# A change to a kernel

A Trainium2 kernel in raw Bass. Each change is traced through the code before it is run; then its result is given, and at the end why.

## The inputs

From the reference program:

~~~python
kernel_name = 'mk_audio_tower_d1_tok_audfeat512_r4_ddf76b'
~~~

The reference program's inputs, by name, type and shape:

~~~text
x: float32 [128, 750, 64]
L0_tok_w_off: float32 [32, 64, 16]
L0_tok_b_off: float32 [32]
L0_tok_w_def: float32 [128, 64, 16]
L0_tok_b_def: float32 [128]
L0_tok_cls_token: float32 [1, 1, 128]
L0_attn_Wq: float32 [128, 128]
L0_attn_Wk: float32 [128, 128]
L0_attn_Wv: float32 [128, 128]
L0_attn_W1: float32 [16, 256]
L0_attn_b1: float32 [16]
L0_attn_W2: float32 [1, 16]
L0_attn_b2: float32 [1]
L0_ffn_gate_w: float32 [8, 128]
L0_ffn_w1: float32 [8, 128, 128]
L0_ffn_b1: float32 [8, 128]
L0_ffn_w2: float32 [8, 128, 128]
L0_ffn_b2: float32 [8, 128]
L0_ffn_sw1: float32 [128, 128]
L0_ffn_sb1: float32 [128]
L0_ffn_sw2: float32 [128, 128]
L0_ffn_sb2: float32 [128]
~~~

## The kernel

This version passes the check below. Parts that the changes do not touch are left out, as marked.

~~~python
import concourse.bass as bass
from concourse import mybir
from contextlib import ExitStack
B, L, C = 128, 750, 64
K = 16
W = L // K
D = 128
S = W + 1
NB = 8
GB = 6
UNITS = B // NB
FULLER = (0, 4, 8, 12)
LP = 768
WP = LP // K
NG = 4
BP = NB // 2
GP = GB // 2
WG = WP // 16
NBLK = BP * WG
GBLK = GP * WG
XCOLS = 32 * NBLK
GCOLS = 32 * GBLK
TOK = GCOLS + 2 * W
COLS = NB * S
# ... lines 25 to 30 stand in the diff
RN = COLS // RT
OBLK = -(-COLS // 32)
OLAST = COLS - 32 * (OBLK - 1)
QG = 6
QH = 4 * QG
EPS = 1e-5
# ... lines 37 to 51 stand in the diff
    "tensor": {"n0": 2, "m0": 1},
    "vector": {"n0": 2, "g0": -1, "n1": 2, "m1": 1, "r7": 0, "g1": -1, "r8": 0, "m2": 1, "g2": -1, "m3": 1, "g3": -1, "m4": 1, "r10": 0, "g4": -1, "r11": 0, "n2": 2, "r12": 0, "r6": 0, "c0": 2, "c1": 2, "c2": 2, "r13": 0},
    "scalar": {"m0": 1, "r6": 0},
    "sync": {"e0": 1, "e1": 1, "e2": 1},
}
ORDER = {
    "tensor": ("gc fs m1 r7 n1 g0 f0 r8 ds m2 r9 f1 m3 n2 g1 r10 m4 f2 n3 d0 g2 m5 m51 f3 n4 m52 d1 r11 n5 f4 g3 "
               "d2 f5 g4 r12 d3 n6 n7 f6 g5 b3 d4 g6 f7 a3 d5 g7 a4 d6 d7 d8 m0 n0").split(),
    "scalar": ("k0 gc fs r7 k1 f0 k2 r9 f1 m3 k3 k4 m41 m4 k5 f2 k6 m5 m51 k7 k8 f3 k9 m52 f4 k10 k11 f5 h0 r12 "
# ... lines 61 to 66 left out
def wait(eng, sem, n):
    if isinstance(n, int) and n <= 0:
        return
    eng.wait_ge(sem, n)
class Chain:
    def __init__(self, eng, sem):
        self.eng, self.sem, self.n = eng, sem, 0
    def __call__(self, ins):
        ins.then_inc(self.sem, 1)
        self.n += 1
        self.eng.wait_ge(self.sem, self.n)
def audio_tower(nc, x, consts, rows, pw, pwx, est, out):
# ... lines 79 to 81 left out
    with ctx:
        def sb(name, shape, dt=fp32):
            return ctx.enter_context(nc.sbuf_tensor(name, shape, dt))
        def sem(name):
            return ctx.enter_context(nc.semaphore(name))
# ... lines 87 to 90 left out
        cs = {name: staged[name] if name in staged else sb("c_" + name, shape) for name, shape in CONSTS}
        ident, center = cs["ident"], cs["center"]
        wof = cs["wof"][:, :].rearrange("p (k o) -> p k o", o=32)
        wdef = cs["wdef"][:, :].rearrange("p (k d) -> p k d", d=D)
        w1e = cs["w1e"][:, :].rearrange("p (e f) -> p e f", f=128)
        w2e = cs["w2e"][:, :].rearrange("p (e f) -> p e f", f=128)
        base = cs["base"][:, :].rearrange("p (t n) -> p t n", n=4)
# ... lines 98 to 100 left out
        b2s = sb("b2s", [72, 128], bf16)
        spread = sb("spread", [128, 128])
        mean1 = sb("mean1", [128, 1])
        tables = sb("tables", [128, 1])
        scoreB = sb("scoreB", [128, 128])
        w1pad = sb("w1pad", [128, 2, 2, 32])
        w2blk = sb("w2blk", [128, 32])
        pe_b = sb("pe_b", [128, S])
        cls_pe = sb("cls_pe", [128, 1])
# ... lines 110 to 118 stand in the diff
        rowb = sb("rowb", [128, GBLK])
        idx = [sb(f"idx{p}", [128, GBLK * 4], i32) for p in range(2)]
        G = [sb(f"G{p}", [128, GBLK * 4, 2 * C]) for p in range(2)]
        VAL = sb("VAL", [128, WG * 4, C])
        VT = sb("VT", [128, KP, GCOLS + 2 * W])
        PXB = [sb(f"PXB{p}", [128, NG * WP * 8]) for p in range(2)]
        WYB = [sb(f"WYB{p}", [128, WP * 8]) for p in range(2)]
        XN = [sb(f"XN{p}", [128, 2, CH * C]) for p in range(2)]
        HT = [sb(f"HT{p}", [128, CH // 2, NG, HW]) for p in range(2)]
# ... lines 128 to 133 left out
        XNE = sb("XNE", [128, 2, CH * C])
        PXE = sb("PXE", [128, NG * WP * 8])
# ... lines 136 to 170 left out
        bank = [ctx.enter_context(nc.psum_tensor(f"bank{i}", [128, 512], fp32)) for i in range(8)]
        bank3b = bank[3][:, :].bitcast(bf16)
        awp = bank[1][:, 384:384 + GBLK * 8].rearrange("p (k s) -> p k s", s=2)
        HCB, LNB = (6, 5), (7, 5)
        def cols(t):
            return bank[t][:, 0:COLS]
        const_in, zeroed, psum_zeroed, setup_psum, setup_mats, dve_consts = (
            sem(n) for n in ("const_in", "zeroed", "psum_zeroed", "setup_psum", "setup_mats", "dve_consts"))
        pwx_out, xnx_in, pxx_in, wyx_in = (sem(n) for n in ("pwx_out", "xnx_in", "pxx_in", "wyx_in"))
        blk_in, lneg_in = sem("blk_in"), sem("lneg_in")
        ident_in, first_in = sem("ident_in"), sem("first_in")
        est_full, est_ready, est_out, est_in = sem("est_full"), sem("est_ready"), sem("est_out"), sem("est_in")
        x_in = [sem(f"x_in{j}") for j in range(BP)]
        gathered = [[sem(f"gathered{p}{j}") for j in range(GP)] for p in range(2)]
        xn_in, px_in, wy_in, out_done = ([sem(f"{n}{p}") for p in range(2)] for n in ("xn_in", "px_in", "wy_in", "out_done"))
        pw_out = sem("pw_out")
# ... lines 187 to 192 stand in the diff
        abs_ready, hat_ready, dense_full, dense_read = (
            sem(n) for n in ("abs_ready", "hat_ready", "dense_full", "dense_read"))
        hc_full, sq_ready, hc_ready, var_full, diag_ready, rstd_full, z_ready = (
            [sem(f"{n}{i}") for i in range(2)] for n in ("hc_full", "sq_ready", "hc_ready", "var_full", "diag_ready", "rstd_full", "z_ready"))
        hqk_full, y_full, y_ready, v_full, v_ready, add_ready, th_ready = (
            sem(n) for n in ("hqk_full", "y_full", "y_ready", "v_full", "v_ready", "add_ready", "th_ready"))
        s_full, sc_ready, exp_ready, p_ready, pt_full, pt_ready, av_full, h1_ready = (
            sem(n) for n in ("s_full", "sc_ready", "exp_ready", "p_ready", "pt_full",
                             "pt_ready", "av_full", "h1_ready"))
        gl_full, lg_ready, gexp_ready, c_ready, ct_full, ct_ready = (
            sem(n) for n in ("gl_full", "lg_ready", "gexp_ready", "c_ready", "ct_full", "ct_ready"))
        up_full, he_ready, cb_full, ge_ready, down_done, yacc_full, h2_ready, outs_ready = (
            sem(n) for n in ("up_full", "he_ready", "cb_full", "ge_ready", "down_done", "yacc_full", "h2_ready",
                             "outs_ready"))
        passed = sem("passed")
        dve_chain, act_chain = sem("dve_chain"), sem("act_chain")
        def load_first(eng, parts):
            for bp in parts:
                src = x[bass.ds(2 * bp, 2), :].rearrange("b (t w g n) -> g w b t n", t=WG, w=16, g=NG)
                for g in range(NG):
                    eng.dma_start(xt[32 * g:32 * g + 32, WG * bp:WG * bp + WG, :], src[g]).then_inc(x_in[bp], 16)
        def fuller_before(u):
            return sum(f < u for f in FULLER)
        def dense_before(u):
            return 2 * u + 2 * fuller_before(u)
        def later(u):
            return WG if u == 0 else 0
        def steps(engine, pieces, first, last):
            for s in range(first, last):
# ... lines 222 to 227 left out
        def _(sp):
            def load_x(m, h):
                u = 2 * m + h
                for bp in range(BP):
                    if not (isinstance(m, int) and u == 0):
                        sp.wait_ge(x_turned, 4 * (u - 1) + bp + 1)
                    src = x[bass.ds(NB * u + 2 * bp, 2), :].rearrange(
                        "b (t w g n) -> g w b t n", t=WG, w=16, g=NG)
                    for g in range(NG):
                        sp.dma_start(xt[32 * g:32 * g + 32, WG * bp:WG * bp + WG, :], src[g]).then_inc(x_in[bp], 16)
            def next_x(m, h):
                if not (isinstance(m, int) and 2 * m + h < 1):
                    load_x(m, h)
# ... lines 241 to 266 stand in the diff
                    wy = pwx[v:v + 1, 0].rearrange("a (g n) -> g a n", g=NG)
                    for g in range(NG):
                        sp.dma_start(WYE[32 * g:32 * g + 32, :], wy[g].broadcast_to([32, WP * 8])).then_inc(wyx_in, 16)
            def load_rows(m, h):
                u = 2 * m + h
                if not (isinstance(m, int) and m == 0):
                    sp.wait_ge(dense_read, dense_before(u - 1))
                sp.dma_start(XN[h][:, :, :], x[bass.ds(NB * u + GB, 2), :].rearrange(
                    "b (p n) -> p b n", p=128)).then_inc(xn_in[h], 16)
                if u in FULLER:
                    v = fuller_before(u)
                    if v:
                        sp.wait_ge(dense_read, dense_before(FULLER[v - 1] + 1))
                    sp.dma_start(XNE[:, :, :], x[NB * u + GB - 2:NB * u + GB, :].rearrange(
                        "b (p n) -> p b n", p=128)).then_inc(xnx_in, 16)
            def write_estimate(a):
                def piece(m, h):
                    u = 2 * m + h
                    sp.wait_ge(est_ready, 2 * u + a + 1)
                    dst = est[bass.ds(u, 1), a].rearrange("u g p k -> p (u g) k")
                    sp.dma_start(dst, EST[0:128:4, a, :].rearrange("p (g k) -> p g k", k=S)).then_inc(est_out, 16)
                return piece
            def read_estimate(m, h):
                u = 2 * m + h
                src = est[bass.ds(u, 1)].rearrange("u a g (j b) k -> (u a g j) (b k)", j=4)
                sp.wait_ge(est_out, 2 * 16 * (u + 1))
                sp.dma_start(SC[:, :, 0:S], src[0:S, 0:COLS].rearrange("q (b k) -> q b k", k=S)).then_inc(est_in, 16)
            def store(m, h):
                u = 2 * m + h
                sp.wait_ge(outs_ready, u + 1)
                dst = out[bass.ds(COLS * u, 32 * (OBLK - 1)), :].rearrange("(k i) (g j) -> g i k j", i=32, g=4)
                end = out[bass.ds(COLS * u + 32 * (OBLK - 1), OLAST), :].rearrange("i (g j) -> g i j", g=4)
                for g in range(4):
                    sp.dma_start(dst[g], OUTS[h][32 * g:32 * g + 32, 0:OBLK - 1, :]).then_inc(out_done[h], 16)
                    sp.dma_start(end[g], OUTS[h][32 * g:32 * g + OLAST, OBLK - 1, :]).then_inc(out_done[h], 16)
            load_first(sp, (0, 2))
            for name, _s in CONSTS[NFIRST:NFIRST + 1]:
                sp.dma_start(cs[name][:, :], consts[name]).then_inc(lneg_in, 16)
# ... lines 305 to 307 left out
            for h in range(2):
                sp.wait_ge(out_done[h], 8 * 16 * UNITS // 2)
        @block.gpsimd
        def _(pool):
            for name, _s in CONSTS[1:NFIRST]:
                pool.dma_start(cs[name][:, :], consts[name]).then_inc(first_in, 16)
            pool.dma_start(ident[:, :], consts["ident"]).then_inc(ident_in, 16)
# ... lines 315 to 323 left out
            def gathers(m, h):
                u = 2 * m + h
                for bp in range(GP - 1 if u in FULLER else GP):
                    if u == 0 and bp == 0:
                        pool.wait_ge(idx_first, 1)
                    else:
                        pool.wait_ge(idx_ready, u + 1)
                    if not (isinstance(m, int) and m == 0):
                        pool.wait_ge(g_free, GP * u - 5 + bp)
                    pool.sem_inc(passed, 1)
                    for k in range(4 * WG):
                        col = 4 * WG * bp + k
                        pool.indirect_dma_start(
                            out=G[h][:, col, :], out_offset=None, in_=x.rearrange("b (l c) -> (b l) c", c=C),
                            in_offset=bass.IndirectOffsetOnAxis(ap=idx[h][:, col:col + 1], axis=0),
                        ).then_inc(gathered[h][bp], 16)
            for u in range(UNITS):
                gathers(u // 2, u % 2)
        @block.scalar
        def _(act):
            chain = Chain(act, act_chain)
            load_first(act, (1, 3))
            def offsets_out(m, h):
# ... lines 347 to 352 stand in the diff
                act.wait_ge(off_first, 1)
                act.activation(off4[:, 0:32 * WG], bank[5][:, 0:32 * WG], ACT.Identity,
                               bias=cs["boff"][:, 0:1]).then_inc(off_first_ready, 1)
# ... lines 356 to 368 stand in the diff
                e = e01[h][:, :, :, :].rearrange("p t n s -> p (t n s)")
                act.activation(e, e, ACT.Relu, bias=1.0, scale=-1.0).then_inc(e_ready, 1)
            def hats(b, half):
                def distances(m, h):
                    u = 2 * m + h
                    if b >= 2 and u not in FULLER:
                        return
                    n = 2 * (dense_before(u) + b) + half
                    src, bb = (PXB[h][:, :], b) if b < 2 else (PXE[:, :], b - 2)
                    if b == 0 and half == 0:
                        act.wait_ge(px_in[h], 16 * (m + 1))
                    if b == 2 and half == 0:
# ... lines 381 to 388 stand in the diff
                    if b >= 2 and u not in FULLER:
                        return
                    act.wait_ge(abs_ready, 3 * (2 * (dense_before(u) + b) + half + 1))
                    rows_ = HT[half][:, :, :, :].rearrange("p c g n -> p (c g n)")
                    act.activation(rows_, rows_, ACT.Relu, bias=1.0, scale=-1.0).then_inc(hat_ready, 1)
                return distances, values
            def squares(ln):
                def piece(m, h):
# ... lines 397 to 400 left out
            def value_rows(m, h):
                u = 2 * m + h
                act.wait_ge(v_full, u + 1)
                wait(act, av_full, u)
                act.activation(V[:, :, :], bank[7][:, :].rearrange("p (b n) -> p b n", n=128), ACT.Copy).then_inc(v_ready, 1)
            def hidden_tanh(u, half):
                act.wait_ge(add_ready, 2 * u + half + 1)
                q0, q1 = (0, QH) if half == 0 else (QH, S)
# ... lines 409 to 418 left out
            def estimates(a):
                def piece(m, h):
                    act.wait_ge(est_full, 2 * (2 * m + h) + a + 1)
                    act.activation(EST[:, a, :], bank[7][:, 0:QG * S], ACT.Copy).then_inc(est_ready, 1)
                return piece
            def m6(m, h):
                act.wait_ge(sc_ready, 2 * m + h + 1)
                for b in range(NB):
                    ins = act.activation(SC[:, b, 0:S], SC[:, b, 0:S], ACT.Exp, bias=smx[:, b:b + 1],
# ... lines 428 to 442 left out
            def shared_hidden(m, h):
                u = 2 * m + h
                act.wait_ge(up_full, 9 * u + 1)
                wait(act, outs_ready, u)
                act.activation(HS[:, 0:COLS], cols(2), ACT.Relu, bias=cs["fb1"][:, E:E + 1]).then_inc(he_ready, 1)
            def hidden(e):
                def piece(m, h):
                    u = 2 * m + h
                    act.wait_ge(up_full, 9 * u + e + 2)
                    wait(act, ge_ready, 8 * u + e - 3)
                    act.activation(HE[e % 4][:, :], cols(2), ACT.Relu, bias=cs["fb1"][:, e:e + 1]).then_inc(he_ready, 1)
# ... lines 454 to 461 left out
            pieces.update({f"{'hkkk'[b]}{4 * max(b - 1, 0) + 2 * half + i}": hats(b, half)[i]
                           for b in range(4) for half in range(2) for i in range(2)})
# ... lines 464 to 466 left out
            for name, _s in CONSTS[NFIRST + 1:]:
                act.dma_start(cs[name][:, :], consts[name]).then_inc(const_in, 16)
# ... lines 469 to 474 left out
            act.activation(scoreB[:, :], bank[2][:, 0:128], ACT.Copy, scale=float(D) ** -0.5).then_inc(setup_mats, 1)
            act.wait_ge(zeroed, 9)
            for qk in range(2):
                for par in range(2):
                    act.activation(w1pad[:, qk, par, H * par:H * par + H], bank[3 + qk][:, 0:H], ACT.Copy).then_inc(setup_mats, 1)
            steps("scalar", pieces, 0, UNITS + 2)
        @block.vector
        def _(dve):
            chain = Chain(dve, dve_chain)
            for b in range(8):
                dve.memset(bank[b][:, :], 0.0).then_inc(psum_zeroed, 1)
            dve.wait_ge(first_in, 16 * (NFIRST - 1))
            chain(dve.tensor_copy(rowb[:, :], cs["rowbase"][:, :]))
            dve.wait_ge(psum_zeroed, 8)
            def turn_x(bp):
                def piece(m, h):
                    u = 2 * m + h
                    dve.wait_ge(x_in[bp], 16 * NG * (u + 1))
                    if bp == 0:
                        wait(dve, off_full, u)
                    dve.transpose(XT[:, :, 96 * bp:96 * bp + 96].rearrange("p q (t i) -> p t q i", i=32),
                                  xt[:, WG * bp:WG * bp + WG, :].rearrange("p t (q i) -> p t q i", i=32)).then_inc(x_turned, 1)
                return piece
            def stage_a(m, h):
                u = 2 * m + h
                dve.wait_ge(ot_full, u + 1)
                wait(dve, nw_abs, u)
# ... lines 502 to 516 stand in the diff
                dve.tensor_tensor(idx[h][:, 4 * a:4 * z].rearrange("p (t n) -> p t n", n=4), rrg,
                                  rowb[:, a:z].unsqueeze(2).broadcast_to([128, z - a, 4]), ALU.add).then_inc(placed, 1)
                wait(dve, e_abs, 2 * u)
                ins = dve.scalar_tensor_tensor(rest[:, a:z, :], rrg, ROUND, pxg, ALU.subtract, ALU.subtract)
                if rested:
                    ins.then_inc(rested, 1)
                else:
                    chain(ins)
            def first_places():
                dve.wait_ge(ot_first, 1)
                dve.transpose(offT[:, 0:WG, :].rearrange("p t r -> p (t r)"), bank[5][:, 0:32 * WG]).then_inc(ot_first_read, 1)
                dve.wait_ge(ot_first_read, 1)
                places(0, 0, WG, idx_first, None)
            def rstd(ln):
                def piece(m, h):
                    dve.wait_ge(var_full[ln], 2 * m + h + 1)
                    chain(dve.tensor_scalar(var[:, :], bank[LNB[ln]][0:RT, COLS:COLS + RN], EPS, None, ALU.add))
                    chain(dve.tensor_scalar(ishift[:, :], var[:, :].bitcast(i32), 1, None, ALU.logical_shift_right))
                    chain(dve.tensor_scalar(ry[:, :].bitcast(i32), ishift[:, :], -1.0, float(0x5F1FFFF9), ALU.mult, ALU.add))
                    chain(dve.scalar_tensor_tensor(nt_[:, :], ry[:, :], -0.703952253, ry[:, :], ALU.mult, ALU.mult))
                    chain(dve.tensor_tensor(nt_[:, :], nt_[:, :], var[:, :], ALU.mult))
                    chain(dve.scalar_tensor_tensor(ry[:, :], nt_[:, :], 1.68191391, ry[:, :], ALU.add, ALU.mult))
                    chain(dve.tensor_tensor(nt_[:, :], ry[:, :], ry[:, :], ALU.mult))
                    chain(dve.tensor_tensor(nt_[:, :], nt_[:, :], var[:, :], ALU.mult))
                    chain(dve.scalar_tensor_tensor(nt_[:, :], nt_[:, :], -10.0 / 3.0, nt_[:, :], ALU.add, ALU.mult))
                    chain(dve.scalar_tensor_tensor(ry[:, :], nt_[:, :], 5.0, ry[:, :], ALU.add, ALU.mult))
                    dve.tensor_tensor(diag[ln][:, :, :], ident[0:RT, 0:RT].unsqueeze(1).broadcast_to([RT, RN, RT]),
                                      ry[:, :].unsqueeze(2).broadcast_to([RT, RN, RT]), ALU.mult).then_inc(diag_ready[ln], 1)
                return piece
            def normalize(ln):
                def piece(m, h):
                    dve.wait_ge(rstd_full[ln], 2 * m + h + 1)
                    dve.wait_ge(hc_ready[ln], 2 * m + h + 1)
                    if ln:
                        dve.tensor_tensor(Z2[h][:, :], HC[1], cols(5), ALU.mult).then_inc(z_ready[1], 1)
                    else:
                        dve.tensor_tensor(Z[:, :, 0:S], HC[0].rearrange("p (b s) -> p b s", b=NB),
                                          cols(7).rearrange("p (b s) -> p b s", b=NB), ALU.mult).then_inc(z_ready[0], 1)
                return piece
            def combine(bp):
                def piece(m, h):
                    u = 2 * m + h
                    if bp == GP - 1 and u in FULLER:
                        return
# ... lines 561 to 567 stand in the diff
                    n = 4 * WG
                    pairs = G[h][:, k0:k0 + n, :].rearrange("p k (s c) -> p k s c", s=2)
                    chain(dve.tensor_tensor(pairs, pairs, awp[:, k0:k0 + n, :].unsqueeze(3).broadcast_to([128, n, 2, C]), ALU.mult))
                    dve.tensor_tensor(VAL[:, :, :], pairs[:, :, 0, :], pairs[:, :, 1, :], ALU.add).then_inc(g_free, 1)
                    dve.wait_ge(g_free, GP * u + bp + 1)
                    if bp == 0:
                        wait(dve, tok_full, u)
                    dve.transpose(VT[:, :, 96 * bp:96 * bp + 96].rearrange("p q (t i) -> p t q i", i=32),
                                  VAL[:, :, :].rearrange("p (t n) (c i) -> p t (n c) i", t=WG, i=32)).then_inc(vt_ready, 1)
                return piece
            def dense_out(b):
                def piece(m, h):
                    u = 2 * m + h
# ... lines 581 to 587 stand in the diff
                        src = WYB[h][:, :]
                    else:
                        dve.wait_ge(wyx_in, 16 * NG * (fuller_before(u) + 1))
# ... lines 591 to 597 stand in the diff
                    if b == 3:
                        dve.wait_ge(dense_read, dense_before(u + 1))
                        dve.sem_inc(g_free, 1)
                        dve.sem_inc(vt_ready, 1)
                return piece
            def b3(m, h):
                dve.wait_ge(tok_full, 2 * m + h + 1)
                got = bank[0][:, 0:GCOLS].rearrange("p (a w i) -> p a i w", a=GP, i=2)
                dst = h0[h][:, 0:GB, 1:S].rearrange("p (a i) w -> p a i w", i=2)
                for a in range(GP):
                    dve.tensor_tensor(dst[:, a], got[:, a, :, 0:W], pe_b[:, 1:S].unsqueeze(1).broadcast_to([128, 2, W]), ALU.add)
                dve.tensor_tensor(h0[h][:, GB:NB, 1:S], bank[0][:, GCOLS:TOK].rearrange("p (b w) -> p b w", b=2),
                                  pe_b[:, 1:S].unsqueeze(1).broadcast_to([128, 2, W]), ALU.add).then_inc(h0_ready, 1)
            def m3(m, h):
                dve.wait_ge(hqk_full, 2 * m + h + 1)
                chain(dve.tensor_scalar(hq[:, :], bank[6][:, 0:S], cs["b1h"][:, 0:1], None, ALU.add))
                pair_sums(0)
            def pair_sums(half):
                q0, q1 = (0, QH) if half == 0 else (QH, S)
                dve.tensor_tensor(TH[:, q0:q1, :], hq[:, q0:q1].unsqueeze(2).broadcast_to([128, q1 - q0, S]),
                                  bank[6][:, S:2 * S].unsqueeze(1).broadcast_to([128, q1 - q0, S]), ALU.add).then_inc(add_ready, 1)
            def m4(m, h):
                pair_sums(1)
            def m6(m, h):
                dve.wait_ge(s_full, 2 * m + h + 1)
                sc = bank[6][0:S, 0:COLS].rearrange("p (b s) -> p b s", b=NB)
                dve.wait_ge(est_in, 16 * (2 * m + h + 1))
                chain(dve.scalar_tensor_tensor(SC[:, :, 0:S], sc, cs["b2col"][0:S, 0:1], SC[:, :, 0:S], ALU.add, ALU.add))
                dve.tensor_reduce(smx[:, :], SC[:, :, 0:S], AX.X, ALU.max, negate=True).then_inc(sc_ready, 1)
            def m7(m, h):
                dve.wait_ge(exp_ready, 2 * m + h + 1)
                chain(dve.reciprocal(sinv[:, :], ssum[:, :]))
                dve.tensor_tensor(SC[:, :, 0:S], SC[:, :, 0:S], sinv[:, :].unsqueeze(2).broadcast_to([S, NB, S]),
                                  ALU.mult).then_inc(p_ready, 1)
            def m8(m, h):
                dve.wait_ge(av_full, 2 * m + h + 1)
                dve.tensor_tensor(h1[h][:, :], cols(5), h0[h][:, :, :].rearrange("p b s -> p (b s)"), ALU.add).then_inc(h1_ready, 1)
            def m12(m, h):
                u = 2 * m + h
                dve.wait_ge(gl_full, u + 1)
                glv = bank[5][0:RT, 0:RN * E].rearrange("p (t e) -> p t e", e=E)
                chain(dve.reduce_max(gmx[:, :], glv, AX.X))
                dve.tensor_tensor(lg[:, :, :], glv, gmx[:, :].unsqueeze(2).broadcast_to([RT, RN, E]),
# ... lines 641 to 649 left out
            def m14(m, h):
# ... lines 651 to 657 left out
                wait(dve, ct_full, 2 * m + h)
# ... lines 659 to 664 left out
            def weighted(e):
                def piece(m, h):
# ... lines 667 to 669 left out
                    wait(dve, down_done, 9 * u + e - (2 if e >= 4 else 3))
                    dve.tensor_tensor(GE[e % 4][:, :], HE[e % 4][:, :], cols(3), ALU.mult).then_inc(ge_ready, 1)
                return piece
            def d8(m, h):
                dve.wait_ge(yacc_full, 2 * m + h + 1)
                dve.scalar_tensor_tensor(h2[:, 0:COLS], cols(4), cs["sb2"][:, 0:1], h1[h][:, :], ALU.add, ALU.add).then_inc(h2_ready, 1)
# ... lines 676 to 694 left out
            dve.tensor_copy(identb[:, :], ident[:, :]).then_inc(dve_consts, 1)
            dve.wait_ge(const_in, 16 * (len(CONSTS) - NFIRST - 1))
            dve.tensor_copy(selb[:, :, :].rearrange("p e n -> p (e n)"), cs["sel"][:, :]).then_inc(dve_consts, 1)
            dve.tensor_scalar(pe_b[:, :], cs["peT"][:, :], cs["bdef"][:, 0:1], None, ALU.add).then_inc(dve_consts, 1)
            dve.tensor_tensor(cls_pe[:, :], cs["cls"][:, :], cs["peT"][:, 0:1], ALU.add).then_inc(dve_consts, 1)
            chain(dve.tensor_copy(b2t[0][:, :], cs["b2rep"][:, :]))
            chain(dve.tensor_tensor(b2r, cs["b2rep"][:, :], b2t[0][:, :], ALU.subtract))
            chain(dve.tensor_copy(b2t[1][:, :], b2r))
            chain(dve.tensor_tensor(b2t[2][:, :], b2r, b2t[1][:, :], ALU.subtract))
            chain(dve.tensor_scalar(b2r, b2t[0][:, :], cs["b2mask"][:, 0:1], None, ALU.mult))
            for i in range(1, 3):
                ins = dve.scalar_tensor_tensor(b2r if i == 1 else b2s[:, :], b2t[i][:, :], cs["b2mask"][:, i:i + 1], b2r,
                                               ALU.mult, ALU.add)
# ... lines 708 to 711 left out
            chain(dve.tensor_scalar(least[:, :], cs["tri"][0:RT, :], -TINY, TINY, ALU.mult, ALU.add))
            for p in range(2):
                chain(dve.tensor_copy(h0[p][:, :, 0:1], cls_pe[:, :].unsqueeze(1).broadcast_to([128, NB, 1])))
# ... lines 715 to 717 left out
        def _(pe):
            def b3(m, h):
                u = 2 * m + h
                if u == 0:
                    pe.wait_ge(const_in, 16 * (len(CONSTS) - NFIRST - 1))
                pe.wait_ge(vt_ready, GP * (u + 1))
                pe.wait_ge(dense_read, dense_before(u + 1))
                for q in range(KP):
                    mm = pe.matmul(bank[0][:, 0:TOK], wdef[:, q, :], VT[:, q, :], start=(q == 0), stop=(q == KP - 1))
                mm.then_inc(tok_full, 1)
            def a3(m, h):
                u = 2 * m + h
                if isinstance(m, int) and u < 2:
                    wait(pe, ot_read, u)
                else:
                    pe.wait_ge(h0_ready, u - 1)
                pe.wait_ge(x_turned, 4 * (u + 1))
                offsets(bank[0], 32 * later(u), XCOLS).then_inc(off_full, 1)
            def offsets(psum, c, z):
                for r in range(2):
                    for g in range(4):
                        q = 4 * r + g
                        mm = pe.matmul(psum[32 * g:32 * g + 32, c:z], wof[:, q, :], XT[:, q, c:z],
                                       start=(r == 0), stop=(r == 1), skip_group_check=True)
                return mm
            def a4(m, h):
# ... lines 744 to 746 left out
                pe.matmul(bank[0][:, c:XCOLS], cs["selm"][:, :], off4[:, c:XCOLS], start=True, stop=True).then_inc(ot_full, 1)
            def first_places():
                pe.wait_ge(x_turned, 1)
                offsets(bank[5], 0, 32 * WG).then_inc(off_first, 1)
                pe.wait_ge(off_first_ready, 1)
                pe.matmul(bank[5][:, 0:32 * WG], cs["selm"][:, :], off4[:, 0:32 * WG], start=True, stop=True).then_inc(ot_first, 1)
            def dense(b, half):
                def piece(m, h):
                    u = 2 * m + h
                    if b >= 2 and u not in FULLER:
                        return
                    rows_, bb = (XN[h], b) if b < 2 else (XNE, b - 2)
                    if half == 0:
                        if b:
                            pe.wait_ge(dense_read, dense_before(u) + b)
                        elif u >= UNITS - 1:
                            pe.wait_ge(h0_ready, u)
                        else:
                            pe.wait_ge(ot_read, u + 2)
                        if b < 2:
                            pe.wait_ge(xn_in[h], 16 * (m + 1))
                        else:
                            pe.wait_ge(xnx_in, 16 * (fuller_before(u) + 1))
                    pe.wait_ge(hat_ready, 2 * (dense_before(u) + b) + half + 1)
                    for c in range(2):
                        for k in range(CH // 2):
                            ch = CH // 2 * half + k
                            for g in range(NG):
                                mm = pe.matmul(bank[0][32 * g:32 * g + 32, HW * c:HW * c + HW],
                                               rows_[:, bb, C * ch + 32 * c:C * ch + 32 * c + 32], HT[half][:, k, g, :],
# ... lines 777 to 779 left out
            def centered(ln):
                def piece(m, h):
                    u = 2 * m + h
                    if ln:
                        pe.wait_ge(h1_ready, u + 1)
                        src = h1[h][:, :]
                    else:
                        wait(pe, sc_ready, u)
                        pe.wait_ge(h0_ready, u + 1)
                        src = h0[h][:, :, :].rearrange("p b s -> p (b s)")
                    pe.matmul(cols(HCB[ln]), center[:, :], src, start=True, stop=True).then_inc(hc_full[ln], 1)
                return piece
            def variance(ln):
                def piece(m, h):
# ... lines 794 to 796 left out
                    else:
                        wait(pe, est_ready, 2 * u)
                    pe.wait_ge(sq_ready[ln], u + 1)
                    for t in range(RN):
                        mm = pe.matmul(bank[LNB[ln]][0:RT, COLS + t:COLS + t + 1], SQ[ln][:, RT * t:RT * t + RT], mean1[:, :],
# ... lines 802 to 847 left out
            def m7(m, h):
                pe.wait_ge(p_ready, 2 * m + h + 1)
                wait(pe, lg_ready, 2 * m + h)
# ... lines 851 to 867 left out
            def gc(m, h):
                u = 2 * m + h
                pe.wait_ge(c_ready, u + 1)
                wait(pe, ge_ready, 8 * u)
# ... lines 872 to 875 left out
            def up(e):
                def piece(m, h):
                    u = 2 * m + h
                    if e == E:
                        wait(pe, he_ready, 9 * u)
# ... lines 881 to 893 left out
            def down(e):
                def piece(m, h):
                    u = 2 * m + h
                    if e == E:
                        pe.wait_ge(he_ready, 9 * u + 1)
                        wait(pe, h2_ready, u)
# ... lines 900 to 906 left out
            pieces = {"m0": centered(0), "m1": variance(0), "m2": spread_rstd(0), "m3": m3, "m4": values, "m5": m5,
                      "m51": estimate(0), "m52": estimate(1), "r7": m7, "r8": m8, "r9": centered(1), "r10": variance(1),
                      "r11": spread_rstd(1), "r12": m12,
                      "gc": gc, "fs": up(E), "ds": down(E), "d8": d8, "b3": b3, "a3": a3, "a4": a4}
            pieces.update({f"n{2 * b + half}": dense(b, half) for b in range(4) for half in range(2)})
# ... lines 912 to 914 left out
            pe.wait_ge(first_in, 16 * (NFIRST - 1))
# ... lines 916 to 921 left out
            pe.wait_ge(const_in, 16 * (len(CONSTS) - NFIRST - 1))
# ... lines 923 to 925 left out
            pe.matmul(bank[2][:, 0:128], cs["wq"][:, :], cs["wk"][:, :], start=True, stop=True).then_inc(setup_psum, 1)
            pe.matmul(bank[3][:, 0:H], cs["wq"][:, :], cs["w1qT"][:, :], start=True, stop=True).then_inc(setup_psum, 1)
            pe.matmul(bank[4][:, 0:H], cs["wk"][:, :], cs["w1kT"][:, :], start=True, stop=True).then_inc(setup_psum, 1)
            pe.wait_ge(setup_mats, 5)
            steps("tensor", pieces, 0, UNITS + 2)
def kernel(**inputs):
    import numpy as np
    import concourse.bacc as bacc
    from concourse.bass_utils import run_bass_kernel_spmd
    f = np.float32
    a = {n: np.asarray(v) for n, v in inputs.items()}
    p = np.arange(128)
    def taps(w):
        o = w.shape[0]
        return w.reshape(o, 2, 32, NG, 4).transpose(3, 2, 4, 1, 0).reshape(128, KP * o)
    pos = np.arange(S, dtype=f)[:, None]
    div = np.exp(np.arange(0, D, 2, dtype=f) * f(-np.log(10000.0) / D))
    pe = np.zeros((S, D), f)
    pe[:, 0::2] = np.sin(pos * div)
    pe[:, 1::2] = np.cos(pos * div)
    g, i = p // 32, p % 32
# ... lines 947 to 956 stand in the diff
            selm[:, r // 4, 4 * gg + r % 4, gg, r] = 1
    sel = np.zeros((3, 3, E, E, 128), f)
    for e in range(E):
        sel[:, 0, e, e] = 1
    xp = np.zeros((B, LP, C), f)
    xp[:, 0:L] = a["x"]
# ... lines 963 to 969 stand in the diff
        "w1qT": W1[:, :D].T, "w1kT": W1[:, D:].T, "b1h": np.tile(a["L0_attn_b1"], NB)[:, None],
        "gwT": a["L0_ffn_gate_w"].T, "tri": np.broadcast_to(np.tril(np.ones((E, E), f), -1).reshape(1, 64), (128, 64)),
        "w1e": np.concatenate([a["L0_ffn_w1"], a["L0_ffn_sw1"][None]]).transpose(1, 0, 2).reshape(128, 9 * 128),
        "w2e": np.concatenate([a["L0_ffn_w2"], a["L0_ffn_sw2"][None]]).transpose(1, 0, 2).reshape(128, 9 * 128),
        "fb1": np.concatenate([a["L0_ffn_b1"], a["L0_ffn_sb1"][None]]).T, "sel": sel.reshape(72, E * 128),
        "b2col": np.broadcast_to(a["L0_attn_b2"], (128, 1)), "b2rep": np.tile(a["L0_ffn_b2"], (9, 1)),
        "b2mask": np.repeat(np.tile(np.eye(3, dtype=f), (3, 1)), E, 0), "sb2": a["L0_ffn_sb2"][:, None],
        "w2col": a["L0_attn_W2"].T, "x": xp.reshape(B, LP * C),
# ... lines 978 to 980 left out
    for name, v in host.items():
        v = np.ascontiguousarray(v)
# ... lines 983 to 985 left out
    pw = nc.dram_tensor("pw", (UNITS, 2, NG * WP * 8), mybir.dt.float32, kind="Internal").ap()
    est = nc.dram_tensor("est", (UNITS, 2, QG, 32, S), mybir.dt.float32, kind="Internal").ap()
    pwx = nc.dram_tensor("pwx", (len(FULLER), 2, NG * WP * 8), mybir.dt.float32, kind="Internal").ap()
    audio_tower(nc, aps["x"], aps, aps, pw, pwx, est, out)
    r = run_bass_kernel_spmd(nc, [arrays], core_ids=[0])
    return r.results[0]["out_0"].reshape(B, S, D)
~~~

## The check

Each version is built for the chip and then run in the instruction-level simulator with its race detector on. The run must end, and the outputs must be finite and agree with the reference within bounds. A version can fail by a data race, a semaphore race, a deadlock, NaN or inf, wrong values, a read of memory that it has not written, or a refusal by the build. The simulator fills memory that was never written with NaN and refuses most reads of bytes that still belong to an earlier tile.

## Change 1, to the kernel above

~~~diff
--- before.py
+++ after.py
@@ -25,6 +25,7 @@
 KP = K // 2
 CH = LP // 128
 HW = W * NG
+RCOLS = 32 * WG
 H = 16
 E = 8
 RT = 94
@@ -37,15 +38,15 @@
 ROUND = 8388608.0
 TINY = 2.0 ** -126
 CONSTS = [
-    ("ident", [128, 128]), ("wof", [128, KP * 32]), ("selm", [128, 128]), ("base", [128, NBLK * 4]),
-    ("boff", [128, 1]), ("rowbase", [128, GBLK]),
+    ("ident", [128, 128]), ("wof", [128, KP * 32]), ("selm", [128, 128]), ("base", [128, GBLK * 4]),
+    ("boff", [128, 1]), ("rowbase", [128, GBLK]), ("rowadd", [128, RCOLS]),
     ("lneg", [128, CH]), ("wdef", [128, KP * D]), ("bdef", [128, 1]), ("cls", [128, 1]),
     ("peT", [128, S]), ("center", [128, 128]), ("wq", [128, 128]), ("wk", [128, 128]), ("wvT", [128, 128]),
     ("w1qT", [128, H]), ("w1kT", [128, H]), ("b1h", [128, 1]), ("gwT", [128, E]), ("tri", [128, E * E]),
     ("w1e", [128, 9 * 128]), ("w2e", [128, 9 * 128]), ("fb1", [128, 9]), ("sel", [72, E * 128]), ("b2col", [128, 1]),
     ("b2rep", [72, 128]), ("b2mask", [72, 3]), ("sb2", [128, 1]),
 ]
-NFIRST = 6
+NFIRST = 7
 AHEAD = {"m": 0, "e": 0, "r": -1, "f": -2, "g": -2, "d": -2, "c": 1, "b": 1, "n": 1, "h": 2, "k": 1, "a": 3, "p": 3,
          "q": 3, "y": 3, "t": 4, "x": 4}
 SHIFTED = {
@@ -110,9 +111,10 @@
         xt = sb("xt", [128, NBLK, 4 * C])
         XT = sb("XT", [128, KP, XCOLS])
         off4 = sb("off4", [128, XCOLS])
+        rowx, roww = (off4[:, 2 * RCOLS * i:2 * RCOLS * i + 2 * RCOLS].rearrange("p (e c) -> p e c", c=RCOLS) for i in range(2))
         offT = sb("offT", [128, NBLK, 32])
-        px = sb("px", [128, NBLK, 4])
-        nw = [sb(f"nw{p}", [128, NBLK, 4]) for p in range(2)]
+        px = sb("px", [128, GBLK, 4])
+        nw = [sb(f"nw{p}", [128, GBLK, 4]) for p in range(2)]
         rest = sb("rest", [128, GBLK, 4])
         rr = sb("rr", [128, GBLK, 4])
         e01 = [sb(f"e01{p}", [128, GBLK, 4, 2]) for p in range(2)]
@@ -187,6 +189,7 @@
         x_turned, off_full, off_ready, ot_full, ot_read, idx_ready, pw_ready, rest_ready, e_ready = (
             sem(n) for n in ("x_turned", "off_full", "off_ready", "ot_full", "ot_read", "idx_ready", "pw_ready", "rest_ready", "e_ready"))
         nw_abs, e_abs = sem("nw_abs"), sem("e_abs")
+        rowx_ready, roww_abs = sem("rowx_ready"), sem("roww_abs")
         off_first, off_first_ready, ot_first, ot_first_read, idx_first = (
             sem(n) for n in ("off_first", "off_first_ready", "ot_first", "ot_first_read", "idx_first"))
         g_free, vt_ready, tok_full, h0_ready = (sem(n) for n in ("g_free", "vt_ready", "tok_full", "h0_ready"))
@@ -241,26 +244,28 @@
             def write_positions(m, h):
                 u = 2 * m + h
                 sp.wait_ge(pw_ready, u + 1)
-                for r, t in ((1, px[:, GBLK:NBLK, :]), (0, nw[h][:, GBLK:NBLK, :])):
-                    dst = pw[bass.ds(u, 1), r].rearrange("a (g t i n) -> t (a g) i n", g=NG, t=WG, i=32)
-                    for wg in range(WG):
-                        sp.dma_start(dst[wg], t[:, wg, :]).then_inc(pw_out, 16)
+                for r, t in ((1, rowx), (0, roww)):
+                    dst = pw[bass.ds(u, 1), r].rearrange("a (g n c) -> g (a n) c", g=NG, n=4)
+                    for g in range(NG):
+                        q = 32 * g + 4 * r
+                        sp.dma_start(dst[g], t[q:q + 4, 1, :]).then_inc(pw_out, 16)
                 if u in FULLER:
                     v = fuller_before(u)
-                    for r, t in ((1, px[:, GBLK - WG:GBLK, :]), (0, nw[h][:, GBLK - WG:GBLK, :])):
-                        dst = pwx[v:v + 1, r].rearrange("a (g t i n) -> t (a g) i n", g=NG, t=WG, i=32)
-                        for wg in range(WG):
-                            sp.dma_start(dst[wg], t[:, wg, :]).then_inc(pwx_out, 16)
+                    for r, t in ((1, rowx), (0, roww)):
+                        dst = pwx[v:v + 1, r].rearrange("a (g n c) -> g (a n) c", g=NG, n=4)
+                        for g in range(NG):
+                            q = 32 * g + 4 * r
+                            sp.dma_start(dst[g], t[q:q + 4, 0, :]).then_inc(pwx_out, 16)
             def spread_positions(m, h):
                 u = 2 * m + h
-                sp.wait_ge(pw_out, 6 * 16 * (u + 1))
+                sp.wait_ge(pw_out, 8 * 16 * (u + 1))
                 sp.dma_start(PXB[h][:, :], pw[bass.ds(u, 1), 1].broadcast_to([128, NG * WP * 8])).then_inc(px_in[h], 16)
                 wy = pw[bass.ds(u, 1), 0].rearrange("a (g n) -> g a n", g=NG)
                 for g in range(NG):
                     sp.dma_start(WYB[h][32 * g:32 * g + 32, :], wy[g].broadcast_to([32, WP * 8])).then_inc(wy_in[h], 16)
                 if u in FULLER:
                     v = fuller_before(u)
-                    sp.wait_ge(pwx_out, 6 * 16 * (v + 1))
+                    sp.wait_ge(pwx_out, 8 * 16 * (v + 1))
                     if v:
                         sp.wait_ge(dense_read, dense_before(FULLER[v - 1] + 1))
                     sp.dma_start(PXE[:, :], pwx[v:v + 1, 1].broadcast_to([128, NG * WP * 8])).then_inc(pxx_in, 16)
@@ -347,6 +352,8 @@
                 u = 2 * m + h
                 wait(act, ot_full, u)
                 act.wait_ge(off_full, u + 1)
+                wait(act, pw_out, 8 * 16 * u)
+                wait(act, pwx_out, 8 * 16 * fuller_before(u))
                 c = 32 * later(u)
                 act.activation(off4[:, c:XCOLS], bank[0][:, c:XCOLS], ACT.Identity, bias=cs["boff"][:, 0:1]).then_inc(off_ready, 1)
             def first_offsets_out():
@@ -356,13 +363,17 @@
             def row_hats(m, h):
                 u = 2 * m + h
                 act.wait_ge(ot_read, u + 1)
-                if not (isinstance(m, int) and u < 2):
-                    act.wait_ge(pw_out, 6 * 16 * (u - 1))
-                    wait(act, pwx_out, 6 * 16 * fuller_before(u - 1))
-                act.activation(nw[h][:, :, :], offT[:, :, 0:4], ACT.Abs).then_inc(nw_abs, 1)
+                act.activation(nw[h][:, :, :], offT[:, 0:GBLK, 0:4], ACT.Abs).then_inc(nw_abs, 1)
                 act.wait_ge(nw_abs, u + 1)
                 act.wait_ge(rest_ready, u + 1)
-                act.activation(nw[h][:, :, :], nw[h][:, :, :], ACT.Relu, bias=1.0, scale=-1.0).then_inc(pw_ready, 1)
+                act.activation(nw[h][:, :, :], nw[h][:, :, :], ACT.Relu, bias=1.0, scale=-1.0)
+                first = 0 if u in FULLER else 1
+                act.wait_ge(rowx_ready, u + 1)
+                wait(act, pw_out, 8 * 16 * u)
+                wait(act, pwx_out, 8 * 16 * fuller_before(u))
+                act.activation(roww[:, first:2, :], rowx[:, first:2, :], ACT.Abs).then_inc(roww_abs, 1)
+                act.wait_ge(roww_abs, u + 1)
+                act.activation(roww[:, first:2, :], roww[:, first:2, :], ACT.Relu, bias=1.0, scale=-1.0).then_inc(pw_ready, 1)
                 for i in range(2):
                     act.activation(e01[h][:, :, :, i], rest[:, :, :], ACT.Abs, bias=float(i)).then_inc(e_abs, 1)
                 act.wait_ge(e_abs, 2 * u + 2)
@@ -381,8 +392,8 @@
                         act.wait_ge(pxx_in, 16 * (fuller_before(u) + 1))
                     wait(act, dense_full, n - 1)
                     for c in range(CH // 2):
-                        act.activation(HT[half][:, c, :, :].rearrange("p g (w n) -> p g w n", n=4),
-                                       src.rearrange("p (g w i n) -> p i g w n", g=NG, i=2, n=4)[:, bb, :, 0:W, :],
+                        act.activation(HT[half][:, c, :, :].rearrange("p g (n w) -> p g n w", n=4),
+                                       src.rearrange("p (g n w i) -> p i g n w", g=NG, n=4, i=2)[:, bb, :, :, 0:W],
                                        ACT.Abs, bias=cs["lneg"][:, 3 * half + c:3 * half + c + 1]).then_inc(abs_ready, 1)
                 def values(m, h):
                     u = 2 * m + h
@@ -502,15 +513,19 @@
                 a = later(u)
                 dve.transpose(offT[:, a:NBLK, :].rearrange("p t r -> p (t r)"), bank[0][:, 32 * a:XCOLS]).then_inc(ot_read, 1)
                 dve.wait_ge(ot_read, u + 1)
-                wait(dve, pw_out, 6 * 16 * u)
-                wait(dve, pwx_out, 6 * 16 * fuller_before(u))
-                places(u, a, NBLK, idx_ready, rest_ready)
+                places(u, a, GBLK, idx_ready, rest_ready)
+                first = 0 if u in FULLER else 1
+                wait(dve, pw_out, 8 * 16 * u)
+                wait(dve, pwx_out, 8 * 16 * fuller_before(u))
+                dve.tensor_tensor(rowx[:, first:2, :],
+                                  bank[0][:, XCOLS - RCOLS * (2 - first):XCOLS].rearrange("p (e c) -> p e c", c=RCOLS),
+                                  cs["rowadd"][:, :].unsqueeze(1).broadcast_to([128, 2 - first, RCOLS]),
+                                  ALU.add).then_inc(rowx_ready, 1)
                 dve.wait_ge(idx_ready, u + 1)
                 chain(dve.tensor_scalar(rowb[:, :], rowb[:, :], float(NB * LP), None, ALU.add))
             def places(u, a, z, placed, rested):
                 h = u % 2
                 chain(dve.tensor_tensor(px[:, a:z, :], offT[:, a:z, 4:8], base[:, a:z, :], ALU.add))
-                z = min(z, GBLK)
                 pxg, rrg = px[:, a:z, :], rr[:, a:z, :]
                 chain(dve.tensor_scalar(rrg, pxg, -0.5, 0.0, ALU.add, ALU.max))
                 chain(dve.tensor_scalar(rrg, rrg, float(L - 2), ROUND, ALU.min, ALU.add))
@@ -561,7 +576,7 @@
                     if bp == 0:
                         dve.wait_ge(e_ready, u + 1)
                         chain(dve.tensor_tensor(awp.rearrange("p (t n) s -> p t n s", n=4), e01[h][:, :, :, :],
-                                                nw[h][:, 0:GBLK, :].unsqueeze(3).broadcast_to([128, GBLK, 4, 2]), ALU.mult))
+                                                nw[h][:, :, :].unsqueeze(3).broadcast_to([128, GBLK, 4, 2]), ALU.mult))
                     skipped = sum(f <= u and f % 2 == h for f in FULLER) if bp == GP - 1 else 0
                     dve.wait_ge(gathered[h][bp], 16 * 4 * WG * (m + 1 - skipped))
                     k0 = 4 * WG * bp
@@ -581,7 +596,7 @@
                     if b >= 2 and u not in FULLER:
                         return
                     dve.wait_ge(dense_full, 2 * (dense_before(u) + b + 1))
-                    got = bank[0][:, 0:2 * HW].rearrange("p (c w n) -> p c n w", c=2, n=4)
+                    got = bank[0][:, 0:2 * HW].rearrange("p (c n w) -> p c n w", c=2, n=4)
                     if b < 2:
                         dve.wait_ge(wy_in[h], 16 * NG * (m + 1))
                         dst = VT[:, :, GCOLS + W * b:GCOLS + W * b + W].rearrange("p (n c) w -> p c n w", c=2)
@@ -591,7 +606,7 @@
                         dst = VT[:, :, GCOLS - 96:GCOLS].rearrange("p (n c) (w i) -> p c n i w", c=2, i=2)[:, :, :, b - 2, 0:W]
                         src = WYE[:, :]
                     wait(dve, tok_full, u)
-                    wy = src.rearrange("p (w i n) -> p i n w", i=2, n=4)[:, b % 2, :, 0:W]
+                    wy = src.rearrange("p (n w i) -> p i n w", n=4, i=2)[:, b % 2, :, 0:W]
                     for c in range(2):
                         ins = dve.tensor_tensor(dst[:, c], got[:, c], wy, ALU.mult)
                     ins.then_inc(dense_read, 1)
@@ -947,10 +962,13 @@
     dydx = np.r_[np.arange(0, 32, 2), np.arange(1, 32, 2)]
     boff = a["L0_tok_b_off"][dydx]
     tap = 4 * g[:, None] + np.arange(4)[None, :]
-    word = (np.arange(NBLK) % WG)[None, :] * 16 + (i // 2)[:, None]
+    word = (np.arange(GBLK) % WG)[None, :] * 16 + (i // 2)[:, None]
     base = (word[:, :, None] * K + tap[:, None, :]).astype(f)
     boff1 = np.concatenate([boff, np.zeros(96, f)])[:, None]
     rowbase = ((np.arange(GBLK) // WG * 2)[None, :] + (i % 2)[:, None]) * LP - ROUND
+    rowadd = np.zeros((NG, 32, RCOLS), f)
+    rowadd[:, 4:8] = (K * (np.arange(RCOLS) // 2))[None, None, :] + 4 * np.arange(NG)[:, None, None] + np.arange(4)[None, :, None]
+    rowadd = rowadd.reshape(128, RCOLS)
     selm = np.zeros((4, 2, K, NG, 32), f)
     for gg in range(NG):
         for r in range(8):
@@ -963,7 +981,7 @@
     W1 = a["L0_attn_W1"]
     host = {
         "ident": np.eye(128, dtype=f), "wof": taps(a["L0_tok_w_off"][dydx]), "selm": selm.reshape(128, 128),
-        "base": base.reshape(128, NBLK * 4), "boff": boff1, "rowbase": rowbase.astype(f),
+        "base": base.reshape(128, GBLK * 4), "boff": boff1, "rowbase": rowbase.astype(f), "rowadd": rowadd,
         "lneg": -(CH * p[:, None] + np.arange(CH)[None, :]).astype(f), "wdef": taps(a["L0_tok_w_def"]),
         "bdef": a["L0_tok_b_def"][:, None], "cls": a["L0_tok_cls_token"].reshape(128, 1), "peT": pe.T,
         "center": (np.eye(128) - 1.0 / D).astype(f), "wq": a["L0_attn_Wq"], "wk": a["L0_attn_Wk"], "wvT": a["L0_attn_Wv"].T,
~~~

### Trace

1. Hunks in order.
   - `RCOLS = 32 * WG` = 96.
   - CONSTS: `base` shrinks to GBLK*4, `rowadd` [128,96] is added, `NFIRST` becomes 7.
   - `rowx`, `roww` are views of `off4`; `px` and `nw` shrink to GBLK.
   - Semaphores `rowx_ready` and `roww_abs` are new.
   - SP: `write_positions` sends 4-partition rows; counts go from 6 to 8 DMAs.
   - ACT: `offsets_out` waits on `pw_out`/`pwx_out`; `row_hats` builds `roww`; hats read (g n w i).
   - DVE: `stage_a` reads `bank[0]` a second time into `rowx`; `places` stops at GBLK; `combine` and `dense_out` views change.
   - Host: `word`, `base`, `rowadd`.

2. Sizes. W=46, WP=48, WG=3, BP=4, GP=3, NBLK=12, GBLK=9, XCOLS=384. `rowx` is `off4[:, 0:192]` as [128,2,96] and `roww` is `off4[:, 192:384]`; both fit. The tensors' own sizes grow by 384 for `rowadd`, less 48 each for `base`, `px` and two `nw`: +192 bytes per partition, alignment aside. The total cannot be formed and the growth is small.

3. Constants. Pool loads `CONSTS[1:NFIRST]`, now six DMAs, 96 on `first_in`; DVE waits `16 * (NFIRST - 1)` = 96 before anything, so `rowadd` is there. `CONSTS[NFIRST:NFIRST + 1]` is still `lneg`, and `const_in` uses `len(CONSTS) - NFIRST - 1`, unchanged in value. This closes.

4. Values. `selm` puts dy of tap 4g+n on partition 32g+n and dx on 32g+4+n. A column within a pair is c = 32t+i, with word 16t+i//2 and batch i%2, so c = 2w+b. `rowadd[:, 4:8]` is 16*(c//2)+4g+n, equal to the old `base`. For u=0 `first`=0, and the PSUM slice is 192:384, pairs 2 and 3; for u=1 it is 288:384, landing in e=1. The DMA of e=1 goes to `pw`, e=0 to `pwx`: these match the old GBLK:NBLK and GBLK-WG:GBLK. Partitions 32g and 32g+4 are picked for r=0 and r=1. DRAM has 4*4*96 = 1536 = NG*WP*8 elements. Source and destination are both [4,96].

5. Consumers. Hats read "(g n w i)" with n stride 96 and w stride 2, and write (n w) into 184 columns. The matmul keeps that order, so `got` as "(c n w)" is right. `WYB` per g has 384 = 4*48*2. `dst` in both branches is [n, w]. Values agree.

6. Does `off4` lose data? `rowx(u)` is written after `ot_full` u+1, so PE's a4(u) has read `off4`. `offsets_out(u+1)` waits `pw_out` 128*(u+1) and `pwx_out` 128*fuller_before(u+1): all DMAs of unit u have read the rows. For u=1 that is 128 and 128. ACT's own readings are covered by `pw_ready`, which SP waits for before it sends those DMAs, and so by the `pw_out` wait. `roww` is written after `rowx_ready`, itself after `ot_full`. Closed.

7. The removed `pw_out` waits in `row_hats` guarded `nw` against the DMA; SP no longer reads `nw`. The removed `pw_ready` on the `nw` Relu was SP's only; DVE reads `nw` after `e_ready`, which follows it on ACT. `offT` is protected by `wait(dve, nw_abs, u)`. `roww` Abs to Relu has `roww_abs`.

8. Semaphore counts. Units cannot overlap on `pw_out`: `roww(u+1)` waits 128*(u+1) before `pw_ready` rises. Wait values are whole totals; the last is 2048 after unit 15. Closed.

9. Deadlock. `offsets_out(u)` now needs `write_positions(u-1)`, which needs `pw_ready` u from ACT's previous unit. DVE's `rowx(u)` needs the same. ACT's `rowx_ready` wait needs only DVE work before its own `idx_ready` wait. SP's order is left out; no printed line closes a cycle.

10. The second read of `bank[0]`. `ot_read` is incremented by the transpose, the first DVE instruction of `stage_a`. Afterwards come the `places` chain and then the read of `bank[0][:, XCOLS - RCOLS * (2 - first):XCOLS]`, which raises only `rowx_ready`. Who may write `bank[0]` meanwhile?

11. Writer one: `dense(0, 0)` of unit v waits `pe.wait_ge(ot_read, u + 2)`, that is, the transpose of unit v+1. It then writes columns 0:184 and 184:368. The `rowx` read of v+1 is at 288:384, or 192:384. For v=4: PE waits `ot_read` 6, raised by stage_a(5)'s transpose, while `rowx(5)` is still some six or more DVE instructions away. Columns 288:368 are common, and it is the same bank and quadrants. The Trainium skill's page on PSUM says an engine's write against another's read on one bank and quadrant is a collision even at different columns.

12. Does another wait of n0 order it? `xn_in` 16*(m+1) comes from `load_rows`, gated from unit 2 on by `dense_read` of the units up to v-2: no. `hat_ready` 2*dense_before(v)+1 comes from ACT's hats of unit v, which need `px_in` of unit v, hence `pw_out` of v, not `rowx_ready` of v+1. It would order if ACT issued `row_hats(v+1)` before those hats' values. In the printed part of the scalar order h0 stands after f5 and before the cut; the positions of h1 and `row_hats` are left out. PE's d6 and d7 precede n0 and wait for DVE's weighting; whether that comes after `stage_a` is left out too.

13. Writer two: a3 of u=1 waits `wait(pe, ot_read, u)` = 1 and `x_turned` 8, then writes `bank[0][:, 0:384]`. `rowx(0)` reads 192:384 after `ot_read` 1. `x_turned` 8 comes from `turn_x` of unit 1, which waits only `off_full` 1; its place against stage_a(0) on DVE is left out. From unit 2 on, a3 waits `h0_ready`, a later event on that bank.

14. No hunk touches PE: its release of `bank[0]` remains the transpose's semaphore, which used to be DVE's last read of that bank. `rowx_ready` is waited on by ACT alone. Both explicit `ot_read` waits suggest that the other waits did not already imply the order, though the unseen piece order could supply it.

15. Weighing: layouts, constants, `off4` reuse and counts close. The open fault is the late `bank[0]` read against PE's dense or offsets matmuls, which only unseen engine order could cover. The forecast is a data race on PSUM bank 0; wrong values would be secondary.

Verdict before the run: it fails with a data race (chance of passing: 36 in 100).

### Result

The version failed with a data race.

~~~text
PsumBankConflict: PSUM bank conflict (core 0): DVE READ(bank0) and the earlier PE WRITE(bank0) both use PSUM bank 0, partitions 0-31, and nothing orders them: the earlier instruction is PE instruction #40 and engine DVE is only synchronized with PE instructions through #27.
Prior Instruction I-7838 :  PE Matmult out=[dt.float32@bank0_set+184:[[512, 32], [1, 184]]] in=[dt.float32@HT0_set:[[2208, 128], [1, 184]], dt.float32@XN0_set+32:[[768, 128], [1, 32]]] start_tensor_calc=False stop_tensor_calc=False tile_size=(128, 32) tile_position=(0, 0) 
Current Instruction I-4594 : DVE TensorTensor wait:S[pwx_out]>=128 out=[dt.float32@off4_set+96:[[384, 128], [1, 96]]] in=[dt.float32@bank0_set+288:[[512, 128], [1, 96]], dt.float32@c_rowadd_set:[[96, 128], [1, 96]]] op=AluOpType.add  update:S[rowx_ready]++1
~~~

## Trying a fix

Steps 10 and 11 found this: PE instruction #40 (I-7838, columns from 184, `XN0`, `HT0`) is `dense(0, 0)`, and DVE's I-4594 (columns from 288) is the `rowx` read. PE is to wait on `rowx_ready`; step 13's a3 waits on `ot_read` in the same way and is changed too.

~~~diff
--- before.py
+++ after.py
@@ -744,5 +744,5 @@
                 u = 2 * m + h
                 if isinstance(m, int) and u < 2:
-                    wait(pe, ot_read, u)
+                    wait(pe, rowx_ready, u)
                 else:
                     pe.wait_ge(h0_ready, u - 1)
@@ -778,5 +778,5 @@
                             pe.wait_ge(h0_ready, u)
                         else:
-                            pe.wait_ge(ot_read, u + 2)
+                            pe.wait_ge(rowx_ready, u + 2)
                         if b < 2:
                             pe.wait_ge(xn_in[h], 16 * (m + 1))
~~~

`rowx_ready` rises once per unit after DVE's last read of the offsets in `bank[0]`, so the counts carry over and both PE writers now follow it. The later a3 waits inherit the order through `h0_ready`. A deadlock is the new risk, but the added `pw_out` and `e_abs` dependencies come from unit u, whose hats `dense` needs anyway. A fault hidden in later units or in the values remains possible; passing is likely. Chance of passing: 83 in 100.

The patched version passed the check.

The run confirms that PE's two waits on `rowx_ready` together pass the check, without a deadlock or wrong values; the patched version was not run on a chip. The patch cures the fault. Up to unit 14, `dense(0, 0)` now waits for the `places` and the `rowx` addition of the next unit. No run tested the `a3` line alone, so its need is not proven.

## Why change 1 failed

The deciding rule, in the message and the Trainium skill's PSUM page, is that two engines on one bank and quadrant must be ordered. Before the change the transpose was DVE's last read of those offsets, so `ot_read` protected it. By that page accesses that overlap in time raise `PSUM_COLLISION`, and a colliding read mostly returns wrong data; here columns 288:368 could also be overwritten (not run).

The trace in hindsight. The forecast was right. Steps 10 and 11 decided it. Step 11's example, dense of unit 4, was not the pair reported: `rowx(5)` would wait for `pwx_out` at 256, and the message shows 128. The pair is likely dense of unit 0 against `rowx` of unit 1; the mechanism is the same. Step 12 left the order of pieces open because it is not fully printed; the message settles that for this pair no such order exists. Step 13's second place, `a3` of unit 1, was no fault: it also waits for `x_turned` 8, and in DVE's order of pieces, which is left out of the print, `turn_x` of unit 1 comes after `stage_a(0)`, so after `rowx(0)`. Step 9 leaned on left-out SP order; the patched version's pass shows no deadlock there. Three slips changed nothing: in step 3 DVE's wait on `first_in` comes after the eight bank memsets, not before anything; in step 6 the values 128 and 128 belong to `offsets_out(1)`, which is u=0 in that step's formula; and in step 13 `turn_x` of unit 1 waits not only for `off_full` but also for `x_in`, whose loads in `load_x` name no wait on `rowx`.

To carry over. When a change adds a later read of a buffer, such as a PSUM bank, that is handed back through a semaphore, check that the next writer is ordered after that new last read, by its own increment or through another chain of waits; the earlier read's increment alone does not order it.
